# A change to a kernel

A Trainium2 kernel in raw Bass. Each change is traced through the code before it is run; then its result is given, and at the end why.

## The inputs

From the reference program:

~~~python
kernel_name = 'mk_gps_d2_gnn_r32_340c74'
~~~

The reference program's inputs, by name, type and shape:

~~~text
x: float32 [3125, 256]
src: int32 [50000]
dst: int32 [50000]
edge_attr_2: float32 [50000, 2]
edge_weight: float32 [50000]
L0_gnn_weight: float32 [256, 256]
L0_gnn_bias: float32 [256]
L0_mix_t: float32 [4]
L0_mix_w_qkv: float32 [256, 384]
L0_mix_mem_kv: float32 [2, 4, 32, 4]
L0_mix_w_out: float32 [128, 256]
L0_mix_b_out: float32 [256]
L0_mix_g_out: float32 [256]
L0_mix_g_pre: float32 [256]
L0_ffn_Wr: float32 [256, 8]
L0_ffn_W1s: float32 [256, 1024]
L0_ffn_b1s: float32 [1024]
L0_ffn_W2s: float32 [1024, 256]
L0_ffn_b2s: float32 [256]
L0_ffn_W1p: float32 [8, 256, 1024]
L0_ffn_b1p: float32 [8, 1024]
L0_ffn_W2p: float32 [8, 1024, 256]
L0_ffn_b2p: float32 [8, 256]
L1_gnn_W_forward: float32 [64, 256]
L1_gnn_W_reverse: float32 [64, 256]
L1_gnn_attn_forward: float32 [1, 4, 64]
L1_mix_Wqkv: float32 [1536, 256]
L1_mix_Wout: float32 [256, 512]
L1_mix_bout: float32 [256]
L1_ffn_W_gat: float32 [256, 16]
L1_ffn_att_src: float32 [4, 4]
L1_ffn_att_dst: float32 [4, 4]
L1_ffn_b_gat: float32 [16]
L1_ffn_ln_gamma: float32 [16]
L1_ffn_ln_beta: float32 [16]
L1_ffn_W1: float32 [4, 256, 512]
L1_ffn_b1: float32 [4, 512]
L1_ffn_W2: float32 [4, 512, 256]
L1_ffn_b2: float32 [4, 256]
L1_ffn_edge_index: int32 [2, 32768]
~~~

## The kernel

This version passes the check below. Parts that the changes do not touch are left out, as marked.

~~~python
import math
from contextlib import ExitStack
import concourse.bass as bass
from concourse import mybir
F32 = mybir.dt.float32
I32 = mybir.dt.int32
BF16 = mybir.dt.bfloat16
ALU = mybir.AluOpType
ACT = mybir.ActivationFunctionType
AX = mybir.AxisListType
ds = bass.ds
P = 128
D = 256
N = 3125
T = -(-N // P)
LAST = N - (T - 1) * P
# ... lines 17 to 19 left out
RING = 8
HALF = RING // 2
FLIGHT = 16
# ... lines 23 to 31 left out
class Chain:
    def __init__(self, eng, sem):
        self.eng, self.sem, self.n = eng, sem, 0
    def then(self, ins, extra=0):
        ins.then_inc(self.sem, 1)
        self.n += 1
        self.eng.wait_ge(self.sem, self.n + extra)
# ... lines 39 to 43 left out
    def sb(self, ctx, name, shape, dt=F32):
        return ctx.enter_context(self.nc.sbuf_tensor(name, shape, dt))
    def sem(self, ctx, name):
        if any(ctx is k for k in self.kept):
# ... lines 48 to 63 left out
def stage_setup(c, ctx):
# ... lines 65 to 68 left out
    c.X = c.sb(ctx, "x", [P, T, D])
# ... lines 70 to 72 left out
    c.before = c.sb(ctx, "before", [P, P])
    c.ones = c.sb(ctx, "ones", [P, 512])
    c.iota = c.sb(ctx, "iota", [P, 512])
    c.part = c.sb(ctx, "part", [P, 1])
# ... lines 77 to 81 left out
    with ExitStack() as s, nc.Block() as block:
# ... lines 83 to 88 left out
        def _(pool):
# ... lines 90 to 100 left out
            for mask, d in ((c.head32, DH0), (c.head64, FEAT)):
                heads = mask[:].rearrange("p (h d) -> p h d", d=d)
# ... lines 103 to 107 left out
class Edges:
    def __init__(self, c, name, count, key, val, payload, ctx, group=GROUP, width=4, rounds=False, heads=()):
# ... lines 110 to 116 left out
        self.groups = self.tiles * P // group
        self.heads = heads
        self.slots = c.nc.dram_tensor(f"slots_{name}", [P * self.tiles + self.per, width], F32, kind="Internal").ap()
# ... lines 120 to 123 left out
    def hold_records(self, c, ctx, then_slots=False):
# ... lines 125 to 131 left out
class Ranking:
# ... lines 133 to 163 left out
    def load(self, sp, rows=False):
# ... lines 165 to 187 left out
        self.ch = Chain(dve, self.step)
        ch = self.ch
# ... lines 190 to 209 left out
        e, ch, words = self.e, self.ch, self.words
# ... lines 211 to 224 left out
    def find(self, dve, buckets, lo, hi, start, keep=False):
        c, ch, cols = self.c, self.ch, slice(lo, hi)
        dve.wait_ge(self.step, ch.n)
        at = ch.n
# ... lines 229 to 253 left out
        ch.n = at + 2 * w
    def compare(self, dve, n, same, upto, hot):
        c, ch = self.c, self.ch
# ... lines 257 to 262 left out
        dve.tensor_tensor(hot[:], by_i(c.iota[:, 0:T], T), by_j(keys, T), ALU.is_equal).then_inc(self.step, 1)
# ... lines 264 to 268 left out
        dve.tensor_reduce(self.reached[:], hot[:].rearrange("p j b -> p b j"), AX.X, ALU.add).then_inc(self.step, 1)
        ch.n += 1
        dve.wait_ge(self.step, ch.n - 1)
        dve.tensor_reduce(seen, same[:], AX.X, ALU.add).then_inc(self.step, 1)
# ... lines 273 to 281 left out
        c, e, ch, cols = self.c, self.e, self.ch, slice(lo, hi)
# ... lines 283 to 297 left out
        c, e, ch = self.c, self.e, self.ch
# ... lines 299 to 308 left out
        e, ch = self.e, self.ch
        dve.wait_ge(self.past_summed, 1)
        ch.then(dve.tensor_scalar(e.group_tile[:], self.ps[0:1, 2 * T:2 * T + e.groups], float(T - 1), None, ALU.min))
def rank_stage(c, block, ctx, e, met_n):
# ... lines 313 to 330 left out
    def _(dve):
# ... lines 332 to 338 left out
        near, far = e.heads
# ... lines 340 to 366 left out
def sort_stage(c, block, ctx, e, met_n):
# ... lines 368 to 399 left out
    cnt_kept, cnt_summed, based, high_made, rest_made, looked, taken = \
        (c.sem(ctx, f"sort_{k}") for k in ("count", "count_summed", "based", "high", "rest", "looked", "taken"))
# ... lines 402 to 413 left out
    def _(pe):
# ... lines 415 to 436 left out
        def same(b):
# ... lines 438 to 441 left out
            for k in range(BATCH):
                row = b % BATCH * 32
# ... lines 444 to 505 left out
    def _(dve):
        ch = Chain(dve, step)
# ... lines 508 to 514 left out
        def equals(b):
# ... lines 516 to 518 left out
            dve.scalar_tensor_tensor(equal[:, b % 2, :, :], c.bank[:, 2 + b % 2, :].rearrange("p (k n) -> p k n", n=P),
                                     KEY_BITS - 0.5, c.before[:].rearrange("p (o n) -> p o n", o=1).to_broadcast(shape),
                                     ALU.is_gt, ALU.mult).then_inc(eq_made, 1)
# ... lines 522 to 547 left out
        for lo in range(0, J, TILE_PIECE):
# ... lines 549 to 568 left out
        total = c.bank[:, 5, 0:T]
# ... lines 570 to 573 left out
        for t in range(T):
            dve.wait_ge(high_made, t + 1)
            dve.scalar_tensor_tensor(by_stripe(parts[:, :, 1, t]), seen[:, :, t, 0:STRIPE], base[:, t:t + 1],
                                     by_stripe(parts[:, :, 0, t]), ALU.add, ALU.subtract).then_inc(rest_made, 1)
        ch.then(dve.tensor_scalar(e.minus[:], e.value[:], -1.0, None, ALU.mult))
        full, last, wide, one = (node[:, k, :] for k in range(4))
# ... lines 580 to 620 left out
BATCH = 4
# ... lines 622 to 626 left out
STATE_W = 24
# ... lines 628 to 679 left out
def scatter_records(c, block, ctx, e, begin=0, end=None):
# ... lines 681 to 684 left out
    def _(pool):
        pool.wait_ge(e.ranked, 1)
        pool.wait_ge(e.filled, 16)
        for j in range(begin, end):
            h, turn = (j - begin) % FLIGHT // HALF, (j - begin) // FLIGHT
            if j in e.heads:
                pool.wait_ge(e.ranked, 2 + e.heads.index(j))
# ... lines 692 to 702 left out
    X = c.X
# ... lines 704 to 727 left out
        ch = Chain(dve, step)
# ... lines 729 to 767 left out
        for j, (lo, hi) in enumerate(pairs):
# ... lines 769 to 783 left out
        for j, (lo, hi) in enumerate(pairs):
# ... lines 785 to 793 left out
def mix0_stage(c, block, ctx, met_n):
# ... lines 795 to 800 left out
    row = c.sb(ctx, "rows0", [P, 3, D])
# ... lines 802 to 832 left out
        (c.sem(ctx, s) for s in ("q_ready", "q_turned", "q_copied", "y0_ready", "y0_out"))
# ... lines 834 to 839 left out
    def _(sp):
# ... lines 841 to 844 left out
        for i, name in enumerate(("b_out0", "g_out0", "gnn0_b")):
            sp.dma_start(row[:, i, :], a[name].partition_broadcast(P)).then_inc(in_w, 16)
# ... lines 847 to 849 left out
        for j, (lo, hi) in enumerate(pairs):
# ... lines 851 to 860 left out
        for j, (lo, hi) in enumerate(pairs):
# ... lines 862 to 908 left out
    def _(act):
# ... lines 910 to 913 left out
        act.activation(k, k, ACT.Exp).then_inc(k_exp, 1)
        act.wait_ge(q_shift, 1)
        act.activation(q[:, 0:T, :], q[:, 0:T, :], ACT.Exp).then_inc(q_exp, 1)
        for g, (lo, hi) in enumerate(fours):
# ... lines 918 to 926 left out
    def _(dve):
        ch = Chain(dve, step)
# ... lines 929 to 935 left out
        for j, (lo, hi) in enumerate(pairs):
# ... lines 937 to 944 left out
            dve.tensor_tensor(x, x, row[:, 2:3, :].to_broadcast([P, hi - lo, D]), ALU.add).then_inc(x_biased, 1)
# ... lines 946 to 948 left out
        dve.tensor_reduce(k_top[:], k.rearrange("p t c -> p c t"), AX.X, ALU.max).then_inc(top_ready, 1)
# ... lines 950 to 957 left out
        by_head = lambda b, lo, hi: b[:, lo * HEADS0:hi * HEADS0].rearrange("p (t h o) -> p t h o", h=HEADS0, o=1)\
            .to_broadcast([P, hi - lo, HEADS0, DH0])
        ch.then(dve.tensor_reduce(q_max[:].rearrange("p (t h) -> p t h", h=HEADS0), qh, AX.X, ALU.max))
        for lo, hi in spans:
# ... lines 962 to 967 left out
        for lo, hi in spans:
# ... lines 969 to 975 left out
        for j, (lo, hi) in enumerate(pairs):
            dve.wait_ge(y_ready, j + 1)
            dve.tensor_tensor(y[:, lo:hi, :], y_bank(j)[:, 0:(hi - lo) * D].rearrange("p (t d) -> p t d", d=D),
                              row[:, 0:1, :].to_broadcast([P, hi - lo, D]), ALU.add).then_inc(y_out, 1)
# ... lines 980 to 1017 left out
    at = HALF * h
    return dve.tensor_tensor(hot[:, at:at + HALF, :], c.iota[:, 0:P].rearrange("p (o n) -> p o n", o=1).to_broadcast(shape),
                             e.slot[:, ds(i * RING + at, HALF), 1:2].to_broadcast(shape), ALU.is_equal)
def gather_rows(c, block, ctx, e, table, width, used):
# ... lines 1022 to 1025 left out
    def _(pool):
        pool.wait_ge(e.slot_in, 16)
        for t in range(e.tiles):
# ... lines 1029 to 1032 left out
            row = e.slot[:, t, 0:1].bitcast(I32)
            pool.indirect_dma_start(e.rows_in[:, k, :], None, table, bass.IndirectOffsetOnAxis(row, 0))\
                .then_inc(e.gathered[k], 16)
def sum0_stage(c, block, ctx, e, placing, ranking):
# ... lines 1037 to 1062 left out
    def _(pe):
        for i in range(steps):
            for h in range(2):
# ... lines 1066 to 1068 left out
                for k in range(HALF * h, HALF * h + HALF):
                    row = (i * RING + k) % FLIGHT
                    pe.wait_ge(e.gathered[row], 16 * ((i * RING + k) // FLIGHT + 1))
# ... lines 1072 to 1081 left out
        ch = Chain(dve, step)
# ... lines 1083 to 1136 left out
CHUNK_TILES = 5
# ... lines 1138 to 1140 left out
def top2_gates(c, dve, ch, ctx, name, logits, n, gates, to_exp, exped):
    sel, pick, weigh = top2_picks(c, dve, ch, ctx, name, logits, n, gates, to_exp)
    weigh(exped)
    return sel, pick
def top2_picks(c, dve, ch, ctx, name, logits, n, gates, to_exp):
# ... lines 1146 to 1148 left out
    top, best = buf("top", [P, T]), buf("best", [P, T])
    wide = lambda b: b[:].rearrange("p (t o) -> p t o", o=1).to_broadcast(s)
# ... lines 1151 to 1153 left out
    for turn in range(2):
        ch.then(dve.tensor_reduce(top[:], rest[:], AX.X, ALU.max))
        if turn == 0:
            ch.then(dve.tensor_tensor(gates, logits, wide(top), ALU.subtract))
            dve.sem_inc(to_exp, 1)
# ... lines 1159 to 1169 left out
    def weigh(exped):
        dve.wait_ge(exped, 1)
# ... lines 1172 to 1181 left out
def clear_slots0(c, block, ctx, er):
# ... lines 1183 to 1188 left out
    def _(act):
        act.wait_ge(zeroed, 1)
        for at in range(0, width, 2048):
# ... lines 1192 to 1194 left out
        act.dma_start(er.states[er.count:er.count + P, :], zero[:, 0:STATE_W]).then_inc(cleared, 16)
# ... lines 1196 to 1202 left out
def router0_stage(c, block, ctx, shared, private, met_n):
# ... lines 1204 to 1208 left out
    gates = c.sb(ctx, "gates0", s3)
# ... lines 1210 to 1216 left out
    at = c.sb(ctx, "slot_at", [P, T, CHOSEN])
# ... lines 1218 to 1220 left out
    part = c.sb(ctx, "shared_out", [P, 2, D])
# ... lines 1222 to 1231 left out
    groups = [(lo, lo + CHUNK_TILES) for lo in range(0, T, CHUNK_TILES)]
    var_ready, rooted, normed, turned, copied = (
        c.sem(ctx, f"norm1_{k}") for k in ("var_ready", "rooted", "normed", "turned", "copied"))
    loaded, ready, to_exp, exped, step, picked, ranked, sums_read, listed = (
        c.sem(ctx, f"router_{k}") for k in ("loaded", "logits", "shifted", "exped", "step", "picked", "counted",
# ... lines 1237 to 1241 left out
    logits, total, earlier = (c.bank[:, b, lo:lo + T * n] for b, lo in ((6, 0), (6, T * n), (7, 0)))
    by_tile = lambda x: x.rearrange("p (t e) -> p t e", e=n)
    @block.vector
    def _(dve):
        ch = Chain(dve, step)
        flat = lambda x: x.rearrange("p t e -> p (t e)")
        def add(j):
# ... lines 1249 to 1257 left out
            dve.tensor_tensor(x, part[:, 0:n, :], x, ALU.add).then_inc(y_done, 1)
# ... lines 1259 to 1302 left out
        for k, mine in ((1, pick), (0, second)):
# ... lines 1304 to 1321 left out
        for k, mine in ((1, pick), (0, second)):
# ... lines 1323 to 1349 left out
        for j, (lo, hi) in enumerate(pairs):
# ... lines 1351 to 1394 left out
    def _(act):
# ... lines 1396 to 1400 left out
        at = 0
# ... lines 1402 to 1409 left out
        act.wait_ge(to_exp, 1)
        act.activation(gates[:], gates[:], ACT.Exp).then_inc(exped, 1)
        act.wait_ge(biases, 32)
        for j, (lo, hi) in enumerate(mine_of):
# ... lines 1414 to 1639 left out
MSG = FEAT + HEADS1
AGG = HEADS1 * (FEAT + 1)
INNER = 512
KV_GROUPS = 2 * INNER // FEAT
# ... lines 1644 to 1647 left out
def shared_rest_stage(c, block, ctx, shared, e1, met_n):
# ... lines 1649 to 1658 left out
    part = c.sb(ctx, "rest_out", [P, D])
# ... lines 1660 to 1668 left out
    groups = [(lo, lo + CHUNK_TILES) for lo in range(0, T, CHUNK_TILES)]
# ... lines 1670 to 1675 left out
    def _(sp):
# ... lines 1677 to 1684 left out
        for g, (lo, hi) in enumerate(groups):
# ... lines 1686 to 1688 left out
        sp.wait_ge(stored, 16 * len(groups))
# ... lines 1690 to 1752 left out
    def _(act):
        def gelus(i):
            if i:
                act.wait_ge(y_ready, i * CHUNK_TILES)
# ... lines 1757 to 1788 left out
    def _(dve):
        ch = Chain(dve, step)
# ... lines 1791 to 1801 left out
        def add(tile):
            dve.wait_ge(y_ready, tile + 1)
            dve.tensor_tensor(part[:], c.bank[:, 4 + tile % 2, 0:D], b2[:, 0, :], ALU.add).then_inc(biased, 1)
# ... lines 1805 to 1807 left out
            dve.tensor_tensor(x, part[:], x, ALU.add).then_inc(y_done, 1)
# ... lines 1809 to 1855 left out
class Mix1:
# ... lines 1857 to 1859 left out
        sb = lambda name, *shape: c.sb(ctx, f"mix1_{name}", [P, *shape])
# ... lines 1861 to 1865 left out
        self.sq = sb("sq", KV_GROUPS, FEAT)
# ... lines 1867 to 1888 left out
    def centre(self, dve, ch):
# ... lines 1890 to 1894 left out
        dve.tensor_tensor(rows, rows, self.mean[:].rearrange("p (g o) -> p g o", o=1)
                          .to_broadcast([P, KD * KV_GROUPS, FEAT]), ALU.subtract).then_inc(self.centred, 1)
    def kv(self, pe, r, b):
# ... lines 1898 to 1903 left out
        _, heads, t = self.units(r)[b]
# ... lines 1905 to 1908 left out
    def add_dots(self, pe, r):
# ... lines 1910 to 1913 left out
        for heads in sorted({h for _, h, _ in self.units(r)}):
            mine = [(b, P if t < T - 1 else LAST) for b, h, t in self.units(r) if h == heads]
# ... lines 1916 to 1932 left out
    def variances(self, dve, ch, r):
        heads = KV_GROUPS // 4
# ... lines 1935 to 1941 left out
        for heads in sorted({h for _, h, _ in self.units(r)}):
# ... lines 1943 to 1945 left out
    def roots(self, act, r):
# ... lines 1947 to 1949 left out
        act.activation(self.rs[:], self.rs[:], ACT.Exp, scale=-0.5).then_inc(self.rooted, 1)
    def scale_v(self, dve, r):
        heads = KV_GROUPS // 4
# ... lines 1953 to 2001 left out
class TableWeights:
# ... lines 2003 to 2008 left out
    def load(self, sp):
        a = self.c.a
        sp.dma_start(self.w[:, :, 0:HID_G], a["w_gat"].rearrange("(k p) n -> p k n", p=P)).then_inc(self.loaded, 16)
# ... lines 2012 to 2037 left out
def gather_messages(c, block, ctx, e):
# ... lines 2039 to 2043 left out
    def _(pool):
        for t in range(e.tiles):
# ... lines 2046 to 2052 left out
            row = e.slot[:, t, 0:1].bitcast(I32)
            pool.indirect_dma_start(c.raw[:, t % RAW_RING, :], None, c.table1, bass.IndirectOffsetOnAxis(row, 0))\
                .then_inc(c.rows_in1[h], 16)
def sum1_stage(c, block, ctx, e, mix, table, experts, met_n):
# ... lines 2057 to 2065 left out
    tops = c.sb(ctx, "round_tops", [P, HEADS1, steps])
# ... lines 2067 to 2072 left out
    top_ready, top_t, diag_ready, spread, shifted, exped = \
        (c.sem(ctx, f"score_{k}") for k in ("top", "top_t", "diag", "spread", "shifted", "exped"))
# ... lines 2075 to 2090 left out
    def _(act):
        def reverse(i):
            for h in range(2):
                act.wait_ge(c.rows_in1[part_of(i, h)], landed(i, h))
            for k in range(RING):
                row = c.raw[:, i % ring_rounds * RING + k, MSG:2 * MSG]
                op = act.activation(row, row, ACT.Copy, scale=e.slot[:, i * RING + k, 3:4])
            op.then_inc(turned_back, 1)
        def exps(i):
            act.wait_ge(shifted, i + 1)
            act.activation(prob[:, i % 2, :, :], prob[:, i % 2, :, :], ACT.Exp).then_inc(exped, 1)
        reverse(0)
        exps(0)
        for i in range(steps):
            act.wait_ge(exped, i + 1)
# ... lines 2106 to 2127 left out
        act.activation(rise, rise, ACT.Exp).then_inc(rise_exped, 1)
# ... lines 2129 to 2171 left out
    def _(dve):
        ch = Chain(dve, step)
# ... lines 2174 to 2178 left out
        def wide(col, i, n):
            return e.slot[:, i * RING:(i + 1) * RING, col:col + 1].to_broadcast([P, RING, n])
        def forward(i):
            for h in range(2):
                dve.wait_ge(c.rows_in1[part_of(i, h)], landed(i, h))
            part = c.raw[:, slots(i), 0:MSG]
            return mark(dve.tensor_tensor(part, part, wide(2, i, MSG), ALU.mult))
        def both(i, scaled):
            dve.wait_ge(step, scaled)
            dve.wait_ge(turned_back, i + 1)
            part = c.raw[:, slots(i), 0:MSG]
# ... lines 2190 to 2220 left out
        def weigh(i, h):
            dve.wait_ge(exped, i + 1)
# ... lines 2223 to 2249 left out
        ch.then(dve.memset(c.agg[:], 0.0))
        ch.then(dve.tensor_scalar(ends[:], e.last_round[0:steps, :], c.part[0:steps, :], None, ALU.is_equal))
# ... lines 2252 to 2290 left out
        ch.then(dve.tensor_tensor(rise, tops[:, :, steps - 1:steps].to_broadcast([P, HEADS1, T]),
                                  c.bank[:, 7, 0:HEADS1 * T].rearrange("p (h t) -> p h t", t=T), ALU.subtract))
        dve.tensor_scalar(rise, rise, 80.0, None, ALU.min).then_inc(rise_ready, 1)
        dve.wait_ge(rise_exped, 1)
        agg = c.agg[:].rearrange("p t (h f) -> p (t h) f", f=FEAT + 1)
        ch.then(dve.scalar_tensor_tensor(den[:].rearrange("p (t h) -> p t h", h=HEADS1), rise.rearrange("p h t -> p t h"),
                                         1e-10, agg[:, :, FEAT].rearrange("p (t h) -> p t h", h=HEADS1),
                                         ALU.mult, ALU.add))
        ch.then(dve.reciprocal(den[:], den[:]))
# ... lines 2300 to 2305 left out
NE1 = 4
HID_G = NE1 * NE1
ROW_G = HID_G + NE1
# ... lines 2309 to 2311 left out
def norm3_table_g_stage(c, block, ctx, er, e1, table, met_n):
    w = table.w
    wide = ROW_G + NE1
# ... lines 2315 to 2323 left out
    table_room = lambda g: c.bank[:, 4 + g % 2, 0:CHUNK_TILES * wide].rearrange("p (t n) -> p t n", n=wide)
# ... lines 2325 to 2328 left out
    c.table_stored, c.table_stores = stored, len(range(0, T, CHUNK_TILES))
    weighed = c.sem(ctx, "sums_weighed")
    met = c.met
    groups = [(lo, lo + CHUNK_TILES) for lo in range(0, T, CHUNK_TILES)]
    a_src = c.tab[:, :, HID_G:ROW_G]
# ... lines 2334 to 2337 left out
    def shares(g):
        lo, hi = groups[g]
        agg = c.agg[:, lo:hi, :].rearrange("p t (h f) -> p (t h) f", f=FEAT + 1)[:, :, 0:FEAT]
        den = c.den1[:, lo * HEADS1:hi * HEADS1].rearrange("p (g o) -> p g o", o=1)\
            .to_broadcast([P, (hi - lo) * HEADS1, FEAT])
        return agg, den
    @block.gpsimd
    def _(pool):
        pool.wait_ge(c.sums_known, 1)
        pool.sem_inc(turns, 1)
        for g in range(1, len(groups)):
            agg, den = shares(g)
            pool.tensor_tensor(agg, agg, den, ALU.mult).then_inc(weighed, 1)
        for g, (lo, hi) in enumerate(groups):
            pool.wait_ge(begun_ready, g + 1)
            if g >= 2:
                pool.sem_inc(turns, 1)
                pool.wait_ge(started[g % 2], 16 * CHUNK_TILES * (g // 2))
# ... lines 2356 to 2360 left out
    def _(sp):
        for g, (lo, hi) in enumerate(groups):
            sp.wait_ge(out, g + 1)
            sp.dma_start(c.table_g[lo * P:hi * P, :].rearrange("(t p) w -> p t w", p=P), c.tab[:, lo:hi, :]).then_inc(stored, 16)
        sp.wait_ge(stored, 16 * len(groups))
        meet(sp, met, met_n)
    @block.scalar
    def _(act):
# ... lines 2369 to 2371 left out
        for g, (lo, hi) in enumerate(groups):
# ... lines 2373 to 2386 left out
    def _(pe):
        def project(t):
            g = t // CHUNK_TILES
            pe.wait_ge(copied, t + 1)
            if t % CHUNK_TILES == 0 and g >= 2:
                pe.wait_ge(taken, g - 1)
            for k in range(KD):
                mm = pe.matmul(table_room(g)[:, t % CHUNK_TILES, :], c.xT[:, k, t * P:(t + 1) * P], w[:, k, :],
                               start=k == 0, stop=k == KD - 1)
            if t % CHUNK_TILES == CHUNK_TILES - 1:
# ... lines 2397 to 2414 left out
    def _(dve):
        ch = Chain(dve, step)
        def rows(g, lo, hi):
            agg, den = shares(g)
# ... lines 2419 to 2421 left out
            else:
                ch.then(dve.tensor_tensor(agg, agg, den, ALU.mult))
            ch.then(dve.tensor_tensor(x, x, agg, ALU.add))
# ... lines 2425 to 2431 left out
        def scales(g, lo, hi):
            dve.wait_ge(rooted, g + 1)
            ch.then(dve.reciprocal(sd[:, lo:hi], sd[:, lo:hi]))
            dve.scalar_tensor_tensor(shift[:, lo:hi], mv[:, lo:hi, 0], -1.0, sd[:, lo:hi], ALU.mult, ALU.mult)\
               .then_inc(scaled, 1)
        def keep_table(g, lo, hi):
            room = table_room(g)
            far = room[:, :, ROW_G:wide]
            dve.wait_ge(ready, g + 1)
            dve.tensor_copy(begun[:, lo:hi, 0:NE1], far).then_inc(begun_ready, 1)
            dve.tensor_copy(c.tab[:, lo:hi, :], room[:, :, 0:ROW_G]).then_inc(out, 1)
            dve.tensor_copy(c.edge_tab[:, lo:hi, 0:NE1], far).then_inc(taken, 1)
        ch.then(dve.memset(begun[:, :, NE1:START_W], 1.0))
        for g, (lo, hi) in enumerate(groups):
            rows(g, lo, hi)
            if g >= 2:
                keep_table(g - 2, *groups[g - 2])
            scales(g, lo, hi)
        for g in range(len(groups) - 2, len(groups)):
            keep_table(g, *groups[g])
        dve.wait_ge(out, len(groups))
        dve.tensor_reduce(low[:], a_src, AX.XY, ALU.min).then_inc(low_ready, 1)
        dve.wait_ge(low_back, 1)
        dve.tensor_reduce(lowd[0:1, 0:1], c.bank[0:1, 6, 0:P], AX.X, ALU.min).then_inc(low_ready, 1)
        dve.wait_ge(low_back, 2)
        ch.then(dve.tensor_scalar(c.lift[:], c.bank[:, 7, 0:1], -1.0, 1.0, ALU.mult, ALU.add))
        ch.then(dve.tensor_scalar(c.high[:], a_src, c.lift[:], None, ALU.add))
# ... lines 2459 to 2463 left out
EXPERTS1, FF1 = 4, 512
EARLY_TURN, EARLY_CARRY = 3, 6
PARTS = 3
SUM_W = NE1 + 1
SUMS = NE1 * SUM_W
def attend_stage(c, block, ctx, er, e1, experts, y, b2, b2_in, met_n):
    a, J = c.a, er.per
# ... lines 2471 to 2477 stand in the diff
        lo = ends_at[0]
# ... lines 2479 to 2485 stand in the diff
    closed = e1.room[:, (NE1 + 1) * J:(NE1 + 2) * J]
    spare = e1.rows[:].bitcast(F32)
    kept_all = c.sb(ctx, "row_in_one", [P, 1])
    closed_all = c.sb(ctx, "row_begins", [P, 1])
    ends = c.sb(ctx, "row_ends", [P, 2, NE1])
# ... lines 2491 to 2495 left out
    rows = c.sb(ctx, "source_rows", [P, 2, wide, ROW_G])
    lifted = c.sb(ctx, "source_lifted", [P, NE1, wide])
    top = c.sb(ctx, "running_max", [P, 2, NE1, wide])
    peak = e1.room[:, (NE1 + 2) * J:(NE1 + 2) * J + 2 * NE1 * (wide + 1)]\
        .rearrange("p (a h w) -> p a h w", a=2, h=NE1)
    args = c.sb(ctx, "edge_weights", [P, 2, NE1, wide])
    data = c.sb(ctx, "weighted_rows", [P, NE1, NE1, wide])
    states = c.sb(ctx, "running_sums", [P, 2, wide, STATE_W])
    ends_peak = c.sb(ctx, "row_peaks", [P, 2, NE1])
    ends_arg = c.sb(ctx, "row_weights", [P, 2, NE1])
    fold = c.sb(ctx, "row_fold", [P, 2, SUMS])
    flat_rows = rows[:].rearrange("p a j w -> p (a j w)")
    fold_keep, fold_t = flat_rows[0:SUMS, 0:P], flat_rows[0:SUMS, P:2 * P]
    carry = c.sb(ctx, "row_carry", [P, STATE_W])
    carry16 = c.sb(ctx, "row_carry_parts", [P, PARTS, STATE_W], BF16)
    best = c.sb(ctx, "node_max", [P, T, NE1])
# ... lines 2512 to 2523 left out
    args_ready, exped = c.sem(ctx, "edge_args_ready"), c.sem(ctx, "edge_args_exped")
# ... lines 2525 to 2530 left out
    max_ready, max_turned = c.sem(ctx, "row_max_ready"), c.sem(ctx, "row_max_turned")
    fold_ready, fold_turned = c.sem(ctx, "row_fold_ready"), c.sem(ctx, "row_fold_turned")
    sums_ready, sums_turned = c.sem(ctx, "row_sums_ready"), c.sem(ctx, "row_sums_turned")
    table_ready, looked = c.sem(ctx, "carry_table_ready"), c.sem(ctx, "carry_looked_up")
    met = c.met
# ... lines 2536 to 2541 stand in the diff
    turns_of_experts = [(x, lo, hi) for x in range(EXPERTS1) for lo, hi in pairs]
    units = len(turns_of_experts)
    FP = FC // 2
    hidden_room = lambda n, f, w: c.bank[:, n % 2 * FP + f // 2, f % 2 * 2 * P:f % 2 * 2 * P + w]
    hid = lambda n, f: hid_parts[n % (LAG + 1) * FP + f // 2][:, f % 2, :]
    out_room = lambda n, i: c.bank[:, 4 + n % 2, i * D:(i + 1) * D]
    def kept(x, lo, hi):
        if x < EXPERTS1 - 1:
# ... lines 2550 to 2552 left out
    def _(pool):
        pool.wait_ge(c.table_stored, 16 * c.table_stores)
        pool.sem_inc(turns, 1)
        for k, (lo, hi) in enumerate(cuts):
# ... lines 2557 to 2566 left out
        for h in range(2):
            pool.wait_ge(stored[h], 16 * len(cuts[h::2]))
            pool.sem_inc(turns, 1)
        for t in range(T):
# ... lines 2571 to 2574 left out
            pool.indirect_dma_start(at_end[:, t, :], None, er.states,
# ... lines 2576 to 2578 left out
    def _(sp):
        sp.dma_start(b2[:].rearrange("p e d -> p (e d)"), a["b2_1"].partition_broadcast(P)).then_inc(b2_in, 16)
        sp.dma_start(c.row_g[:, 0, :], a["b_gat"].partition_broadcast(P)).then_inc(c.row_g_in, 16)
        sp.dma_start(c.row_g[:, 1, :], a["ln_gamma"].partition_broadcast(P)).then_inc(c.row_g_in, 16)
        sp.dma_start(c.row_g[:, 2, :], a["ln_beta"].partition_broadcast(P)).then_inc(c.row_g_in, 16)
        for h in range(2):
            sp.wait_ge(c.starts_sent[h], 16 * CHUNK_TILES * len(range(h, CHUNKS, 2)))
        sp.dma_start(late[:, 0:J * START_W],
                     er.starts[0:er.count, :].rearrange("(p j) w -> p (j w)", p=P)).then_inc(marks_in, 16)
        out = er.states[0:er.count, :].rearrange("(p j) w -> p j w", p=P)
        for k, (lo, hi) in enumerate(cuts):
# ... lines 2590 to 2597 left out
    def _(act):
        def exps(unit):
            for k, (lo, hi) in enumerate(cuts):
                if EXP_AT[k] == unit:
                    act.wait_ge(args_ready, k + 1)
                    act.activation(args[:, :, :, 0:hi - lo], args[:, :, :, 0:hi - lo], ACT.Exp).then_inc(exped, 1)
# ... lines 2604 to 2620 left out
        for n in range(len(turns_of_experts) + LAG):
            if n < len(turns_of_experts):
                gelus(n)
                exps(n)
            if n >= LAG:
                keep(n - LAG)
            if n == units - 1:
                act.wait_ge(args_ready, len(cuts) + 1)
# ... lines 2629 to 2634 stand in the diff
        def spread_rows():
            pe.wait_ge(diag_ready, 1)
            for b, (lo, hi) in enumerate(pieces):
                if b >= 2:
                    pe.wait_ge(spread_used, b - 1)
                pe.matmul(c.bank[:, 6 + b % 2, 0:hi - lo], ones16[:], flat_hot[:, lo:hi], start=True, stop=True)\
# ... lines 2641 to 2654 left out
        def carry_folds():
            pe.wait_ge(fold_ready, 1)
            pe.transpose(side[0:SUMS, 0:P], fold[:, 0, :], c.ident[:])
            pe.transpose(side[0:SUMS, P:2 * P], fold[:, 1, :], c.ident[:]).then_inc(fold_turned, 1)
# ... lines 2659 to 2697 left out
        pe.transpose(side[:, 3 * P:3 * P + SUMS], fold_t, c.ident[0:SUMS, 0:SUMS]).then_inc(sums_turned, 1)
        pe.wait_ge(table_ready, 1)
        for t in range(T):
            out = c.bank[:, 0 if t < FIRST else 1, t % FIRST * STATE_W:(t % FIRST + 1) * STATE_W]
# ... lines 2702 to 2706 left out
    def _(dve):
        ch = Chain(dve, step)
        lift = c.lift[:]
# ... lines 2710 to 2716 left out
        for b, (lo, hi) in enumerate(pieces):
            dve.wait_ge(spread, b + 1 if b + 1 < len(pieces) else len(pieces))
            dve.tensor_tensor(flat_hot[:, lo:hi], c.bank[:, 6 + b % 2, 0:hi - lo], c.part[:].to_broadcast([P, hi - lo]),
# ... lines 2720 to 2724 left out
        ch.then(dve.tensor_reduce(kept_all[:], keep, AX.X, ALU.min))
        ch.then(dve.tensor_scalar(closed_all[:], kept_all[:], 1.0, -NEG, ALU.subtract, ALU.mult))
# ... lines 2727 to 2741 left out
        def chunk(k, lo, hi):
            w, q = hi - lo, k % 2
            r = rows[:, q, 0:w, :]
            src = r[:, :, HID_G:ROW_G].rearrange("p c h -> p h c")
            at, now, was = target[:, :, lo:hi], peak[:, q, :, 1:w + 1], peak[:, q, :, 0:w]
            high = top[:, q, :, 0:w]
            before = cuts[k - 1][1] - cuts[k - 1][0] if k else 0
# ... lines 2749 to 2754 left out
            dve.tensor_scalar(lifted[:, :, 0:w], src, lift, None, ALU.add).then_inc(step, 1)
# ... lines 2756 to 2764 left out
            ch.then(dve.scalar_tensor_tensor(now, high, lift, at, ALU.subtract, ALU.add))
# ... lines 2766 to 2769 left out
            dve.tensor_tensor(weigh, weigh, now, ALU.subtract).then_inc(step, 1)
            dve.tensor_tensor(fade, was, now, ALU.subtract).then_inc(step, 1)
            ch.n += 2
            dve.wait_ge(step, ch.n)
            dve.tensor_tensor(fade, fade, closed[:, lo:hi].rearrange("p (o c) -> p o c", o=1).to_broadcast([P, NE1, w]),
                              ALU.min).then_inc(args_ready, 1)
            if k >= 2:
                dve.wait_ge(stored[q], 16 * (k // 2))
            dve.tensor_copy(states[:, q, 0:w, SUMS:STATE_W].rearrange("p c h -> p h c"), high)
            dve.wait_ge(exped, k + 1)
            dve.tensor_tensor(data[:, :, :, 0:w], r[:, :, 0:HID_G].rearrange("p c (h i) -> p h i c", h=NE1),
# ... lines 2781 to 2783 left out
            for h in range(NE1):
                for i in range(SUM_W):
                    at_w = h * SUM_W + i
# ... lines 2787 to 2792 left out
        def add_biases(begin, end):
            for n in range(begin, end):
# ... lines 2795 to 2797 left out
                    ch.then(dve.tensor_copy(bias_room(x), b2[:, x, :]))
                for t in range(lo, hi):
                    mine = kept(x, t, t + 1)
                    dve.tensor_tensor(mine, mine, bias_room(x).rearrange("p (t k d) -> p t k d", t=1, k=KD), ALU.add)
        biased = 0
        for k, (lo, hi) in enumerate(cuts):
# ... lines 2804 to 2809 stand in the diff
        dve.wait_ge(state_ready, len(cuts))
        last = len(cuts) - 1
        end = cuts[last][1] - cuts[last][0]
        sums_end = states[:, last % 2, end - 1, 0:SUMS]
        dve.tensor_copy(ends[:, 0, :], top[:, last % 2, :, end - 1]).then_inc(max_ready, 1)
        add_biases(biased, EXP_AT[last] - LAG)
# ... lines 2816 to 2821 left out
        ch.then(dve.tensor_copy(carry[:, SUMS:STATE_W], both[:, 0, :]))
        ch.then(dve.scalar_tensor_tensor(ends_peak[:], both, lift,
                                         target[:, :, J - 1:J].rearrange("p h o -> p o h").to_broadcast([P, 2, NE1]),
                                         ALU.subtract, ALU.add))
        ch.then(dve.scalar_tensor_tensor(ends_peak[:], ends_peak[:], 0.2, ends_peak[:], ALU.mult, ALU.max))
        ch.then(dve.tensor_tensor(ends_arg[:, 0, :], peak[:, last % 2, :, end], ends_peak[:, 0, :], ALU.subtract))
        ch.then(dve.tensor_tensor(ends_arg[:, 1, :], ends_peak[:, 1, :], ends_peak[:, 0, :], ALU.subtract))
        dve.tensor_scalar(ends_arg[:, 1, :], ends_arg[:, 1, :], closed_all[:], None, ALU.min).then_inc(args_ready, 1)
        dve.wait_ge(exped, len(cuts) + 1)
        by_head = lambda k: ends_arg[:, k, :].rearrange("p (h o) -> p h o", o=1).to_broadcast([P, NE1, SUM_W])
        ch.then(dve.tensor_tensor(fold[:, 0, :].rearrange("p (h i) -> p h i", h=NE1),
                                  sums_end.rearrange("p (h i) -> p h i", h=NE1), by_head(0), ALU.mult))
        dve.tensor_copy(fold[:, 1, :].rearrange("p (h i) -> p h i", h=NE1), by_head(1)).then_inc(fold_ready, 1)
        dve.wait_ge(fold_turned, 1)
        ch.then(dve.tensor_copy(fold_keep, side[0:SUMS, P:2 * P]))
        dve.tensor_tensor_scan(fold_t, fold_keep, side[0:SUMS, 0:P], 0.0, ALU.mult, ALU.add).then_inc(sums_ready, 1)
        dve.wait_ge(sums_turned, 1)
        ch.then(dve.tensor_copy(carry[:, 0:SUMS], side[:, 3 * P:3 * P + SUMS]))
        for q in range(PARTS):
            ch.then(dve.tensor_copy(carry16[:, q, :], carry[:]))
            if q < PARTS - 1:
                ch.then(dve.tensor_tensor(carry[:], carry[:], carry16[:, q, :], ALU.subtract))
        dve.sem_inc(table_ready, 1)
        dve.wait_ge(looked, 1)
# ... lines 2846 to 2876 stand in the diff
        ch.then(dve.reciprocal(best[:], best[:]))
# ... lines 2878 to 2886 stand in the diff
    diag_made = c.sem(ctx, "gate_diag_made")
    summed = c.sem(ctx, "tiles_summed")
# ... lines 2889 to 2897 stand in the diff
            return y[:, x, t, :].rearrange("p (k d) -> p k d", k=KD)
        return c.xT[:, :, t * P:(t + 1) * P]
    def store(queue, lo, hi):
        queue.dma_start(c.out[lo * P:hi * P, :].rearrange("(t p) d -> p t d", p=P), c.X[:, lo:hi, :]).then_inc(stored, 16)
# ... lines 2902 to 2908 stand in the diff
    @block.scalar
    def _(act):
        act.wait_ge(c.gates_known, 1)
        for n, t in enumerate(pe_tiles):
            if n >= 2:
                act.wait_ge(summed, n - 1)
            for x in range(EXPERTS1):
                op = act.activation(diag[:, n % 2, x, :], c.ident[:], ACT.Copy, scale=c.gates1[:, t, x:x + 1])
            op.then_inc(diag_made, 1)
        for lo, hi in zip((0,) + STORED_WITH[:-1], STORED_WITH):
            act.wait_ge(added, hi)
            store(act, pe_tiles[lo], min(pe_tiles[hi - 1] + 1, T - 1))
# ... lines 2921 to 2923 left out
    def _(pe):
        for n, t in enumerate(pe_tiles):
            pe.wait_ge(diag_made, n + 1)
            if n >= 4:
                pe.wait_ge(added, n - 3)
            for x in range(EXPERTS1):
                mm = pe.matmul(c.bank[:, n % 4, 0:D].rearrange("p (k d) -> p k d", k=KD), diag[:, n % 2, x, :], row(x, t),
                               start=x == 0, stop=x == EXPERTS1 - 1)
            mm.then_inc(summed, 1)
        meet(pe, met, met_n)
    @block.vector
    def _(dve):
        done, taken = 0, 0
        for tiles, upto in zip(mine, ADDED_BEHIND):
            for x in range(EXPERTS1):
# ... lines 2939 to 2945 stand in the diff
            while taken < upto:
                t = pe_tiles[taken]
                dve.wait_ge(summed, taken + 1)
                dve.tensor_tensor(c.X[:, t, :], c.X[:, t, :], c.bank[:, taken % 4, 0:D], ALU.add).then_inc(added, 1)
                taken += 1
        meet(dve, met, met_n)
def gates1_stage(c, block, ctx):
    sq = c.sb(ctx, "score_square", [P, T, HID_G])
    m = c.sb(ctx, "score_mean", [P, T])
    v = c.sb(ctx, "score_var", [P, T])
    s4 = c.sb(ctx, "score4", [P, T, NE1])
    step, var_ready, rooted, to_exp, exped = (c.sem(ctx, f"gates1_{k}") for k in
                                              ("step", "var", "rooted", "shifted", "exped"))
    c.gates_known = c.sem(ctx, "gates1_known")
    shape = [P, T, HID_G]
    @block.scalar
    def _(act):
        act.wait_ge(var_ready, 1)
        act.activation(v[:], v[:], ACT.Sqrt).then_inc(rooted, 1)
        act.wait_ge(to_exp, 1)
        act.activation(c.gates1[:], c.gates1[:], ACT.Exp).then_inc(exped, 1)
    @block.vector
    def _(dve):
        ch = Chain(dve, step)
# ... lines 2970 to 2976 stand in the diff
        ch.then(dve.tensor_tensor(s, s, wide(m), ALU.subtract))
# ... lines 2978 to 2992 stand in the diff
    with ExitStack() as top:
        top.enter_context(nc.allow_non_contiguous_dma("small strided rows"))
        c.kept.append(top)
        stage_setup(c, top)
        c.support = nc.dram_tensor("support", [NP, D], F32, kind="Internal").ap()
# ... lines 2998 to 3003 left out
        with ExitStack() as l0:
            c.kept.append(l0)
            e0 = Edges(c, "gnn0", EDGES, a["src"], a["dst"], a["edge_weight"], l0, group=P, heads=HEADS_RANKED)
# ... lines 3007 to 3024 left out
        if c.upto >= 2:
            with ExitStack() as l1:
                c.kept.append(l1)
                m = 4
                c.table1 = nc.dram_tensor("table1", [NP, 2 * MSG], F32, kind="Internal").ap()
                e1.slot_in = c.sem(l1, "slot_loaded_gnn1")
# ... lines 3031 to 3055 left out
                if c.upto >= 3:
                    c.table_g = nc.dram_tensor("table_g", [NP, ROW_G], F32, kind="Internal").ap()
                    c.tab = c.sb(l1, "tab_g", [P, T, ROW_G])
                    c.edge_tab = c.sb(l1, "edge_tab", [P, T, 2 * NE1])
                    c.high = c.sb(l1, "high", [P, T, NE1])
                    c.lift = c.sb(l1, "lift", [P, 1])
                    c.row_g = c.sb(l1, "row_g", [P, 3, HID_G])
# ... lines 3063 to 3068 stand in the diff
                            c.arena = c.sb(s, "arena", [P, ARENA])
                            c.agg = c.sb(s, "agg1", [P, T, AGG])
                            c.den1 = c.sb(s, "weight_sum", [P, T * HEADS1])
                            mix = Mix1(c, s)
                            table = TableWeights(c, s)
# ... lines 3074 to 3081 left out
                        y = c.sb(l1, "experts_out", [P, EXPERTS1 - 1, T, D])
                        b2 = c.sb(l1, "b2_1", [P, EXPERTS1, D])
                        b2_in = c.sem(l1, "b2_loaded_1")
# ... lines 3085 to 3133 left out
~~~

## The check

Each version is built for the chip and then run in the instruction-level simulator with its race detector on. The run must end, and the outputs must be finite and agree with the reference within bounds. A version can fail by a data race, a semaphore race, a deadlock, NaN or inf, wrong values, a read of memory that it has not written, or a refusal by the build. The simulator fills memory that was never written with NaN and refuses most reads of bytes that still belong to an earlier tile. The race detector takes semaphore waits and drains, with what follows from them, as order. Queue order serves between TensorE's matmuls and transposes, except in the row-tile case below; on another engine it does not order a compute instruction's write after an earlier compute instruction's read, whatever the distance. It also counts as data races, when nothing orders them, two engines on one PSUM bank and 32-partition quadrant, reads included; two matmuls from different row tiles of one tiling mode into one bank and quadrant; and two Pool instructions in which different Q7 cores both read or both write the same 16 partitions, the cores being counted from each operand's start partition. A wait on an engine's compute instruction covers its earlier compute instructions. Most reads of SBUF or PSUM bytes last written under another tensor's name are refused, padding included.

## Change 1, to the kernel above

~~~diff
--- before.py
+++ after.py
@@ -2471,7 +2471,7 @@
     cuts = list(zip(SLOT_CUTS[:-1], SLOT_CUTS[1:]))
     wide = max(hi - lo for lo, hi in cuts)
     assert SLOT_CUTS[-1] == J and SUMS + NE1 == STATE_W
-    late = c.sb(ctx, "marks_then_nodes", [P, T * (2 * STATE_W + 3 * NE1 + 2 * SUMS)])
+    late = c.sb(ctx, "marks_then_nodes", [P, T * (2 * STATE_W + 4 * NE1 + 2 * SUMS)])
     marks = late[:, 0:J * START_W].rearrange("p (j w) -> p j w", w=START_W)
     ends_at = [0]
     def node_part(words):
@@ -2479,7 +2479,8 @@
         ends_at[0] += T * words
         return late[:, lo:lo + T * words]
     at_end, carried = (node_part(STATE_W).rearrange("p (t w) -> p t w", w=STATE_W) for _ in range(2))
-    tops = node_part(3 * NE1).rearrange("p (k t h) -> p k t h", k=3, h=NE1)
+    tops = node_part(2 * NE1).rearrange("p (k t h) -> p k t h", k=2, h=NE1)
+    both_tops = node_part(2 * NE1).rearrange("p (k t h) -> p k t h", k=2, h=NE1)
     agg, part = (node_part(SUMS).rearrange("p (t w) -> p t w", w=SUMS) for _ in range(2))
     target = e1.room[:, 0:NE1 * J].rearrange("p (h j) -> p h j", h=NE1)
     keep = e1.room[:, NE1 * J:(NE1 + 1) * J]
@@ -2536,6 +2537,7 @@
     far = c.edge_tab[:, :, 0:NE1]
     side = c.bank[:, 7, :]
     flat_hot = from_hot[:].rearrange("p t n -> p (t n)")
+    merge_args = flat_hot.bitcast(F32)[:, 0:2 * T * NE1].rearrange("p (k t h) -> p k t h", k=2, h=NE1)
     FIRST = 512 // STATE_W
     pieces = [(lo, min(lo + 512, NP)) for lo in range(0, NP, 512)]
     pairs = tile_pairs()
@@ -2629,6 +2631,8 @@
                 act.activation(ends_arg[:], ends_arg[:], ACT.Exp).then_inc(exped, 1)
         act.wait_ge(args_ready, len(cuts) + 2)
         act.activation(tops, tops, ACT.Exp).then_inc(exped, 1)
+        act.wait_ge(args_ready, len(cuts) + 3)
+        act.activation(merge_args, merge_args, ACT.Exp).then_inc(exped, 1)
         meet(act, met, met_n)
     @block.tensor
     def _(pe):
@@ -2804,6 +2808,15 @@
             chunk(k, lo, hi)
             if k == 0:
                 dve.wait_ge(b2_in, 16)
+                dve.wait_ge(c.row_g_in, 48)
+                by_head = lambda i: c.row_g[:, i, :].rearrange("p (h e) -> p e h", e=NE1)
+                ch.then(dve.tensor_reduce(c.beta4[:], by_head(2), AX.X, ALU.add))
+                ch.then(dve.tensor_scalar(c.beta4[:], c.beta4[:], 1.0 / NE1, None, ALU.mult))
+                ch.then(dve.tensor_scalar(c.row_g[:, 1, :], c.row_g[:, 1, :], 1.0 / NE1, None, ALU.mult))
+                lower = c.ties[:].rearrange("p (e j) -> p e j", j=NE1)
+                index = lambda at: c.iota[:, 0:NE1].rearrange(at, o=1).to_broadcast([P, NE1, NE1])
+                ch.then(dve.tensor_tensor(lower, index("p (o j) -> p o j"), index("p (e o) -> p e o"), ALU.is_lt))
+                ch.then(dve.tensor_scalar(c.ties[:], c.ties[:], -TIE, None, ALU.mult))
             if k + 2 < len(cuts):
                 add_biases(biased, EXP_AT[k] - LAG)
                 biased = EXP_AT[k] - LAG
@@ -2846,31 +2859,38 @@
         for b, (lo, hi) in enumerate(((0, FIRST), (FIRST, T))):
             op = dve.tensor_copy(carried[:, lo:hi, :].rearrange("p t w -> p (t w)"), c.bank[:, b, 0:(hi - lo) * STATE_W])
         ch.then(op)
-        ch.then(dve.tensor_copy(tops[:, 1, :, :], carried[:, :, SUMS:STATE_W]))
-        ch.then(dve.tensor_copy(tops[:, 2, :, :], c.high[:]))
-        ch.then(dve.tensor_tensor(best[:], tops[:, 1, :, :], tops[:, 2, :, :], ALU.max))
+        heads = lambda x: x.rearrange("p t (h i) -> p t h i", h=NE1)
+        weight = lambda x, n: x.rearrange("p t (h o) -> p t h o", o=1).to_broadcast([P, T, NE1, n])
+        total, extra = heads(agg), heads(part)
+        lead = both_tops[:, 1, :, :]
+        pair = lambda x: x.rearrange("p t (o h) -> p o t h", o=1).to_broadcast([P, 2, T, NE1])
+        ch.then(dve.tensor_tensor(best[:], carried[:, :, SUMS:STATE_W], c.high[:], ALU.max))
+        dve.scalar_tensor_tensor(tops[:, 0, :, :], carried[:, :, SUMS:STATE_W], lift, far, ALU.subtract, ALU.add)
+        ch.then(dve.scalar_tensor_tensor(tops[:, 1, :, :], c.high[:], lift, far, ALU.subtract, ALU.add))
+        ch.then(dve.scalar_tensor_tensor(lead, best[:], lift, far, ALU.subtract, ALU.add))
+        ch.then(dve.scalar_tensor_tensor(tops, tops, 0.2, tops, ALU.mult, ALU.max))
+        ch.then(dve.scalar_tensor_tensor(lead, lead, 0.2, lead, ALU.mult, ALU.max))
+        dve.tensor_tensor(tops, tops, pair(lead), ALU.subtract).then_inc(args_ready, 1)
         add_biases(biased, len(turns_of_experts))
+        dve.wait_ge(exped, len(cuts) + 2)
+        ch.then(dve.tensor_copy(merge_args[:, 1, :, :], lead))
+        ch.then(dve.tensor_tensor(total, heads(carried[:, :, 0:SUMS]), weight(tops[:, 0, :, :], SUM_W), ALU.mult))
+        ch.then(dve.tensor_tensor(extra[:, :, :, 0:NE1], heads(c.tab[:, :, 0:HID_G]), weight(tops[:, 1, :, :], NE1), ALU.mult))
+        ch.then(dve.tensor_copy(extra[:, :, :, NE1:SUM_W], weight(tops[:, 1, :, :], 1)))
+        ch.then(dve.tensor_tensor(agg, agg, part, ALU.add))
         for h in range(2):
             dve.wait_ge(ends_in[h], 16 * node_counts[h])
-        ch.then(dve.tensor_copy(tops[:, 0, :, :], at_end[:, :, SUMS:STATE_W]))
-        ch.then(dve.tensor_tensor(best[:], best[:], tops[:, 0, :, :], ALU.max))
-        wide_best = best[:].rearrange("p t (o h) -> p o t h", o=1).to_broadcast([P, 3, T, NE1])
-        ch.then(dve.scalar_tensor_tensor(best[:], best[:], lift, far, ALU.subtract, ALU.add))
-        ch.then(dve.scalar_tensor_tensor(best[:], best[:], 0.2, best[:], ALU.mult, ALU.max))
-        for k in range(3):
-            op = dve.scalar_tensor_tensor(tops[:, k, :, :], tops[:, k, :, :], lift, far, ALU.subtract, ALU.add)
-        ch.then(op)
-        ch.then(dve.scalar_tensor_tensor(tops, tops, 0.2, tops, ALU.mult, ALU.max))
-        dve.tensor_tensor(tops, tops, wide_best, ALU.subtract).then_inc(args_ready, 1)
-        dve.wait_ge(exped, len(cuts) + 2)
-        heads = lambda x: x.rearrange("p t (h i) -> p t h i", h=NE1)
-        weight = lambda k, n: tops[:, k, :, :].rearrange("p t (h o) -> p t h o", o=1).to_broadcast([P, T, NE1, n])
-        total, extra = heads(agg), heads(part)
-        ch.then(dve.tensor_tensor(total, heads(at_end[:, :, 0:SUMS]), weight(0, SUM_W), ALU.mult))
-        ch.then(dve.tensor_tensor(extra, heads(carried[:, :, 0:SUMS]), weight(1, SUM_W), ALU.mult))
-        ch.then(dve.tensor_tensor(agg, agg, part, ALU.add))
-        ch.then(dve.tensor_tensor(extra[:, :, :, 0:NE1], heads(c.tab[:, :, 0:HID_G]), weight(2, NE1), ALU.mult))
-        ch.then(dve.tensor_copy(extra[:, :, :, NE1:SUM_W], weight(2, 1)))
+        at_top = at_end[:, :, SUMS:STATE_W]
+        dve.scalar_tensor_tensor(both_tops[:, 0, :, :], at_top, lift, far, ALU.subtract, ALU.add)
+        ch.then(dve.tensor_tensor(best[:], best[:], at_top, ALU.max))
+        ch.then(dve.scalar_tensor_tensor(lead, best[:], lift, far, ALU.subtract, ALU.add))
+        ch.then(dve.scalar_tensor_tensor(both_tops, both_tops, 0.2, both_tops, ALU.mult, ALU.max))
+        dve.tensor_tensor(merge_args[:, 0, :, :], both_tops[:, 0, :, :], lead, ALU.subtract)
+        ch.then(dve.tensor_tensor(merge_args[:, 1, :, :], merge_args[:, 1, :, :], lead, ALU.subtract))
+        dve.sem_inc(args_ready, 1)
+        dve.wait_ge(exped, len(cuts) + 3)
+        ch.then(dve.tensor_tensor(total, total, weight(merge_args[:, 1, :, :], SUM_W), ALU.mult))
+        ch.then(dve.tensor_tensor(extra, heads(at_end[:, :, 0:SUMS]), weight(merge_args[:, 0, :, :], SUM_W), ALU.mult))
         ch.then(dve.tensor_tensor(agg, agg, part, ALU.add))
         under = best[:].rearrange("p t (h o) -> p t h o", o=1)
         ch.then(dve.tensor_scalar(under, total[:, :, :, NE1:SUM_W], 1e-16, None, ALU.add))
@@ -2878,9 +2898,10 @@
         ch.then(dve.tensor_tensor(heads(c.score16[:]), total[:, :, :, 0:NE1],
                                   under.to_broadcast([P, T, NE1, NE1]), ALU.mult))
         meet(dve, met, met_n)
-BY_PE = (3, 4)
-ADDED_BEHIND = (3, 7, 10)
-STORED_WITH = (7, 10)
+TIE = 1.0e-37
+BY_DVE1, DVE_TILES = 12, 4
+ADDED_BEHIND = (4, 9, 13)
+STORED_WITH = (9, 13)
 def finish_stage(c, block, ctx, y, met_n):
     diag = c.sb(ctx, "gate_diag", [P, 2, EXPERTS1, P])
     gated = c.sem(ctx, "experts_gated")
@@ -2889,9 +2910,8 @@
     added = c.sem(ctx, "tiles_added")
     stored = c.sem(ctx, "stored")
     met = c.met
-    groups = [list(range(lo, min(lo + CHUNK_TILES, T))) for lo in range(0, T, CHUNK_TILES)]
-    mine = [g for k, g in enumerate(groups) if k not in BY_PE]
-    pe_tiles = [t for k in BY_PE for t in groups[k]]
+    mine = [list(range(lo, lo + DVE_TILES)) for lo in range(0, BY_DVE1, DVE_TILES)]
+    pe_tiles = list(range(BY_DVE1, T))
     assert len(mine) == len(ADDED_BEHIND) and ADDED_BEHIND[-1] == len(pe_tiles)
     def row(x, t):
         if x < EXPERTS1 - 1:
@@ -2902,7 +2922,7 @@
     @block.sync
     def _(sp):
         for g, tiles in enumerate(mine):
-            sp.wait_ge(gated, EXPERTS1 * CHUNK_TILES * (g + 1))
+            sp.wait_ge(gated, EXPERTS1 * DVE_TILES * (g + 1))
             store(sp, tiles[0], tiles[-1] + 1)
         sp.wait_ge(stored, 16 * (len(mine) + len(STORED_WITH) + 1))
         meet(sp, met, met_n)
@@ -2939,7 +2959,7 @@
                 for t in tiles:
                     into = c.X[:, t, :].rearrange("p (k d) -> p k d", k=KD)
                     if x:
-                        dve.wait_ge(gated, done - CHUNK_TILES + 1)
+                        dve.wait_ge(gated, done - DVE_TILES + 1)
                     dve.scalar_tensor_tensor(into, row(x, t), c.gates1[:, t, x:x + 1], into, ALU.mult, ALU.add)\
                        .then_inc(gated, 1)
                     done += 1
@@ -2970,7 +2990,6 @@
         s = c.score16[:]
         wide = lambda b: b[:].rearrange("p (t o) -> p t o", o=1).to_broadcast(shape)
         row = lambda i: c.row_g[:, i:i + 1, :].to_broadcast(shape)
-        dve.wait_ge(c.row_g_in, 48)
         ch.then(dve.tensor_tensor(s, s, row(0), ALU.add))
         ch.then(dve.tensor_reduce(m[:], s, AX.X, ALU.add))
         ch.then(dve.tensor_scalar(m[:], m[:], 1.0 / HID_G, None, ALU.mult))
@@ -2978,15 +2997,29 @@
         ch.then(dve.tensor_tensor(sq[:], s, s, ALU.mult))
         ch.then(dve.tensor_reduce(v[:], sq[:], AX.X, ALU.add))
         dve.tensor_scalar(v[:], v[:], 1.0 / HID_G, 1e-5, ALU.mult, ALU.add).then_inc(var_ready, 1)
+        ch.then(dve.tensor_tensor(s, s, row(1), ALU.mult))
+        ch.then(dve.tensor_reduce(s4[:], s.rearrange("p t (h e) -> p t e h", e=NE1), AX.X, ALU.add))
         dve.wait_ge(rooted, 1)
         ch.then(dve.reciprocal(v[:], v[:]))
-        ch.then(dve.tensor_tensor(s, s, wide(v), ALU.mult))
-        ch.then(dve.tensor_tensor(s, s, row(1), ALU.mult))
-        ch.then(dve.tensor_tensor(s, s, row(2), ALU.add))
-        ch.then(dve.tensor_reduce(s4[:], s.rearrange("p t (h e) -> p t e h", e=NE1), AX.X, ALU.add))
-        ch.then(dve.tensor_scalar(s4[:], s4[:], 1.0 / NE1, None, ALU.mult))
-        top2_gates(c, dve, ch, ctx, "1", s4[:], NE1, c.gates1[:], to_exp, exped)
-        dve.sem_inc(c.gates_known, 1)
+        four = [P, T, NE1]
+        by_tile = lambda b: b[:].rearrange("p (t o) -> p t o", o=1).to_broadcast(four)
+        ch.then(dve.tensor_tensor(s4[:], s4[:], by_tile(v), ALU.mult))
+        ch.then(dve.tensor_tensor(s4[:], s4[:], c.beta4[:].rearrange("p (o e) -> p o e", o=1).to_broadcast(four), ALU.add))
+        ch.then(dve.tensor_reduce(m[:], s4[:], AX.X, ALU.max))
+        gates = c.gates1[:]
+        dve.tensor_tensor(gates, s4[:], by_tile(m), ALU.subtract).then_inc(to_exp, 1)
+        square = [P, T, NE1, NE1]
+        over = sq[:].rearrange("p t (e j) -> p t e j", j=NE1)
+        ch.then(dve.tensor_tensor(over, s4[:].rearrange("p t (o j) -> p t o j", o=1).to_broadcast(square),
+                                  s4[:].rearrange("p t (e o) -> p t e o", o=1).to_broadcast(square), ALU.subtract))
+        ch.then(dve.tensor_tensor(over, over, c.ties[:].rearrange("p (o e j) -> p o e j", o=1, j=NE1).to_broadcast(square),
+                                  ALU.is_gt))
+        ch.then(dve.tensor_reduce(s4[:], over, AX.X, ALU.add))
+        dve.wait_ge(exped, 1)
+        ch.then(dve.scalar_tensor_tensor(gates, s4[:], 1.5, gates, ALU.is_lt, ALU.mult))
+        ch.then(dve.tensor_reduce(m[:], gates, AX.X, ALU.add))
+        ch.then(dve.reciprocal(m[:], m[:]))
+        dve.tensor_tensor(gates, gates, by_tile(m), ALU.mult).then_inc(c.gates_known, 1)
 def build(nc, a, out, upto=4):
     c = Core(nc, a, out)
     c.upto = upto
@@ -3063,6 +3096,8 @@
                     c.row_g_in = c.sem(l1, "row_g_loaded")
                     c.score16 = c.sb(l1, "score16", [P, T, HID_G])
                     c.gates1 = c.sb(l1, "gates1", [P, T, NE1])
+                    c.beta4 = c.sb(l1, "beta_of_experts", [P, NE1])
+                    c.ties = c.sb(l1, "tie_limits", [P, NE1 * NE1])
                     experts = LastExperts(c, l1)
                     with nc.Block() as block:
                         with ExitStack() as s:
~~~

### Trace

1. Hunks in order.
- `late` grows from 25\*100 to 25\*104 words per partition.
- `tops` shrinks to 2 planes and `both_tops` (2 planes) is new; `agg` and `part` move by T\*NE1 words.
- `merge_args` is an fp32 view of `from_hot`.
- ACT gains an Exp on `merge_args` behind `args_ready` at len(cuts)+3.
- DVE at k == 0 waits `row_g_in`, then fills `c.beta4`, scales `c.row_g[:, 1, :]` and fills `c.ties`.
- The node merge becomes two steps.
- `finish_stage` is split into DVE tiles 0..11 and PE tiles 12..24.
- `gates1_stage` loses its `row_g_in` wait and `top2_gates`, ranks by comparison, and ends with an increment on its last instruction.
- `build` adds two small tensors.

2. Space and the views of `late`. Growth is 400 + 16 + 64 bytes per partition; the total cannot be formed from the printed lines. The parts need 24+24+8+8+20+20 = 104 words per tile, which equals the new size, so `part` ends exactly at the end of `late`.

3. `merge_args` needs 2\*25\*4 = 200 fp32 words. `flat_hot` spans 3200 elements and is the moving operand beside `ones16`; as bf16 it gives 1600 words. Who else uses those bytes? PE reads them for the carry look-up, and DVE passes `dve.wait_ge(looked, 1)` before the copy into plane 1. The line carrying the `looked` increment is left out. Plane 0 is written by the subtract, so ACT's Exp reads both planes written, and under the tensor's own name.

4. `args_ready` counts: the chunks give len(cuts), `ends_arg` makes +1, `tops` +2, and `dve.sem_inc(args_ready, 1)` +3. That last one is a sequencer increment; could it fire early? The instruction before it is in `ch.then`, so its completion is already waited for, and the unsignalled plane 0 subtract lies before that one. ACT's waits are +2 then +3 in program order, and DVE waits `exped` at len+2 before it makes +3. No cycle.

5. First merge step.
- `best` is the max of carried and high, waited.
- `tops[:, 0]` is unsignalled but covered by the wait on `tops[:, 1]`.
- `lead` is formed and passed through the 0.2 max, each waited.
- `pair(lead)` is [P, 2, T, 4], matching `tops`.
- The subtract reads `lead`; the later overwrite of `lead` comes after `exped` len+2, which follows that subtract.
- The copy of old `lead` to `merge_args[:, 1]` is waited as well.
- `total`, `extra` and `agg` follow one by one in `ch.then`.

6. Second merge step. `both_tops[:, 0]` is unsignalled, then the max into `best` is waited, which covers it. New `lead` is raw, and plane 0 is raw, when the 0.2 max runs over both planes. The old leader saved in `merge_args` was already past its 0.2 max. Exponents are at-new and old-new, both at most 0 because the map is monotone. The sums are total\*exp(old-new) + at_end\*exp(at-new), the same algebra as before. `at_end` is read only after both `ends_in` waits.

7. Constants at k == 0. SP issues `b2` and the three `row_g` loads first, with no wait before them, so 48 is reached. `beta4` is a [P, 4] sum over h, then a quarter. `lower` is 1 where j < e; times -1e-37 that is a normal fp32 number. A tie with j < e gives 0 > -1e-37, true; j = e gives 0 > -0, false. All are chained. The wait removed from `gates1_stage` is covered by this one, on the same engine.

8. `gates1_stage` arithmetic. (s\*gamma/4) is summed over heads, times the reciprocal root, plus `beta4`: equal to the old result. `over` is [P, 25, 4, 4] on `sq`, whose last reader is chained. The count s4 is 0..3 and `is_lt 1.5` keeps ranks 0 and 1. `s4` is overwritten after the subtract into `gates` read it; the waited `over` instruction in between covers that read. The same holds for `m`.

9. End of `gates1_stage`. The old text ended with a waited chain and then `dve.sem_inc(c.gates_known, 1)`. The new text ends with
`dve.tensor_tensor(gates, gates, by_tile(m), ALU.mult).then_inc(c.gates_known, 1)`
and nothing after it on DVE. Who reads `c.gates1` next?
- ACT has `act.wait_ge(c.gates_known, 1)` before its `scale=c.gates1[...]`, so ACT is ordered.
- DVE in `finish_stage` starts with `done, taken = 0, 0`, then x = 0, tiles 0..3. `if x:` is false, so no wait is issued. The first instruction is `dve.scalar_tensor_tensor(into, row(0, 0), c.gates1[:, 0, 0:1], into, ...)`.

It reads gates1 as a per-partition scalar straight behind the instruction that writes it. The Trainium skill's Vector engine page says the per-op DRAIN does not make a same-engine read-after-write safe, and that a `[P,1]` scalar operand is read stale without a semaphore between. This is that form.

10. Can something unseen order it? `meet(dve, met, met_n)` stands at the end of attend, before these stages, and `gates1_stage` has no meet. The calls in `build` are left out; a block boundary between the two stages would order them. But ACT waits on `c.gates_known` at the head of its finish code, which would be needless behind a barrier, so both stages probably run in one block. The next DVE waits, `gated` from done = 4 (value 1), come only after four unordered reads. Those four cover tiles 0..3 of expert 0.

11. Finish split, for other faults.
- `mine` is three groups of 4 and `pe_tiles` is 13 long, with ADDED_BEHIND (4, 9, 13).
- SP waits 16, 32, 48 on `gated`, against 12\*4 = 48 increments.
- For x = 1 the first wait is 4-4+1 = 1, and the last x = 3 trip waits 47-3 = 44, the previous update of that tile.
- PE at n = 4 waits `added` 1, at n = 12 waits 9. DVE at taken = k waits `summed` k+1, which needs `added` k-3. No cycle.
- ACT stores tiles 12..20 and 21..23; tile 24 is the extra store already counted in `len(STORED_WITH) + 1`.

12. Weighing. The merge, the tie rule, the counts and the new split hold on the printed lines. The fault is the read of `c.gates1` by DVE in `finish_stage`, with no wait after DVE's final multiply. Only a barrier, or a wait or drain on DVE, in the unseen `build` lines would save it. The forecast is a data race on `gates1`, reported ahead of any wrong values it might cause.

Verdict before the run: it fails with a data race (chance of passing: 10 in 100).

### Result

The version failed with a data race.

~~~text
RaceCondition: Single-core race (core 0)
READ(gates1) without proper synchronization with prior op WRITE(gates1) which is DVE instruction #4513, but this READ is only synchronized with DVE instructions through #4512.
Prior Instruction I-33344 : DVE TensorTensor wait:S[gates1_step]>=18 out=[dt.float32@gates1_set:[[100, 128], [1, 100]]] in=[dt.float32@gates1_set:[[100, 128], [1, 100]], dt.float32@score_mean_set:[[25, 128], [1, 25], [0, 4]]] op=AluOpType.mult  update:S[gates1_known]++1
Current Instruction I-33509 : DVE TensorScalarPtr out=[dt.float32@x_set:[[6400, 128], [1, 256]]] in=[dt.float32@experts_out_set:[[19200, 128], [1, 256]], dt.float32@gates1_set:[[100, 128], [1, 1]], dt.float32@x_set:[[6400, 128], [1, 256]]] op0=AluOpType.mult reverse0=False op1=AluOpType.add reverse1=False apply_transpose=False is_tensor_scalar_addr=False is_scalar_tensor_tensor=True is_tensor_tensor_scan=False negate_second_output=False  update:S[experts_gated]++1
~~~

## Trying a fix

Step 9 found this fault. I-33344, DVE #4513, is the final multiply that increments `gates1_known`; I-33509 is the first expert update, whose `[1, 1]` operand reads `gates1` while DVE is ordered only through #4512. DVE must itself wait for `c.gates_known`.

~~~diff
--- before.py
+++ after.py
@@ -3021,4 +3021,5 @@
         ch.then(dve.reciprocal(m[:], m[:]))
         dve.tensor_tensor(gates, gates, by_tile(m), ALU.mult).then_inc(c.gates_known, 1)
+        dve.wait_ge(c.gates_known, 1)
 def build(nc, a, out, upto=4):
     c = Core(nc, a, out)
~~~

The wait follows the multiply on DVE, so every later DVE read of `c.gates1` comes after #4513 has completed. The semaphore gets its single increment before DVE waits for 1, and ACT's wait keeps its count, so no cycle arises and no space is used. What remains is a fault behind the first: the 12 and 13 tile split or the tie rule giving wrong values. The printed counts of `gated`, `summed` and `added` agree, so that risk is small. Chance of passing: 91 in 100.

The patched version passed the check.

The run confirms that the added wait removes the race and that outputs agree with the reference; the patched version was not run on a chip. The patch cures the fault: DVE now waits for its own multiply. It gives up only the unsafe overlap of that multiply with the first expert update, and no part of the change. The same wait at the head of DVE's code in `finish_stage` would serve. No hunk was tested alone, so none is proven singly.

## Why change 1 failed

The deciding rule is in the Trainium skill's page on VectorE and in the message: one engine's queue does not order a read after a write. Before the change the DVE tail was `top2_gates(...)` and then `dve.sem_inc(c.gates_known, 1)`. Its final lines are left out, so a waited last write there is likely, not shown.

A chip may be exposed too: the page measured a `[P,1]` scalar operand read stale behind a `tensor_reduce` with no semaphore. That a chip would read this pair stale is inferred from that measurement; neither version was run on a chip.

The trace in hindsight. The forecast was right. Step 9 decided it, with the right pair and the right missing wait, though its "The old text ended with a waited chain" rests on left-out lines of `weigh`. The counts of steps 10 and 11 hold. Step 10 rested on left-out `build` lines; the result settles that no barrier orders the two stages. Step 3 left the increment of `looked` open, and step 2 left the space total open; the patched version has both unchanged and passed, which settles them for the check.

To carry over. When a trailing `sem_inc` behind waited instructions becomes a `then_inc` on the last write, check that the same engine also waits before it next reads that buffer, in the same stage or a later one, above all as a `[P, 1]` scalar.
